# A change to a kernel

A Trainium2 kernel in Tile. Each change is traced through the code before it is run; then its result is given, and at the end why.

## The inputs

From the reference program:

~~~python
kernel_name = 'mk_adaln_d1_jaxref_r4_f4c4b8'
_drawn_inputs = setup_inputs
def setup_inputs(seed: int=0):
    np.random.seed(seed)
    _w = jnp.asarray
    def _L0_attn_setup():
        import jax, jax.numpy as jnp
        import numpy as np
        B, N, D_IN, D_OUT, H = (2, 512, 256, 256, 16)
        HEAD_DIM = D_OUT // H
        key = jax.random.key(seed)
        ks = jax.random.split(key, 8)
        s = 0.02
        return {'x': jax.random.normal(ks[0], (B, N, D_IN), dtype=jnp.float32), 'Wq': jax.random.normal(ks[1], (D_IN, D_OUT), dtype=jnp.float32) * s, 'Wk': jax.random.normal(ks[2], (D_IN, D_OUT), dtype=jnp.float32) * s, 'Wv': jax.random.normal(ks[3], (D_IN, D_OUT), dtype=jnp.float32) * s, 'Wo': jax.random.normal(ks[4], (D_OUT, D_OUT), dtype=jnp.float32) * s, 'bo': jnp.zeros((D_OUT,), dtype=jnp.float32), 'w': jax.random.uniform(ks[5], (H,), dtype=jnp.float32), 'v': jax.random.uniform(ks[6], (H,), dtype=jnp.float32)}
    _L0_attn_in = _L0_attn_setup()
    def _L0_ffn_setup():
        import jax, jax.numpy as jnp
        import numpy as np
        B, S, D = (4, 1024, 256)
        DD = 4 * D
        N_EXPERTS = 8
        CAPACITY = 1.0
        LN_EPS = 1e-05
        key = jax.random.key(seed)
        ks = jax.random.split(key, 8)
        s1 = 1.0 / np.sqrt(D)
        s2 = 1.0 / np.sqrt(DD)
        return {'x': jax.random.normal(ks[0], (B, S, D), jnp.float32), 'gate_w': jax.random.normal(ks[1], (N_EXPERTS, D), jnp.float32) * 0.02, 'ln_w': jnp.ones((D,), jnp.float32), 'ln_b': jnp.zeros((D,), jnp.float32), 'fc1s': jax.random.normal(ks[2], (N_EXPERTS, DD, D), jnp.float32) * s1, 'b1s': jax.random.normal(ks[3], (N_EXPERTS, DD), jnp.float32) * s1, 'fc2s': jax.random.normal(ks[4], (N_EXPERTS, D, DD), jnp.float32) * s2, 'b2s': jax.random.normal(ks[5], (N_EXPERTS, D), jnp.float32) * s2}
    _L0_ffn_in = _L0_ffn_setup()
    _L0_c = _w((lambda *s: np.random.randn(*s).astype(np.float32) * 0.05)(2, 256))
    _L0_wmod = _w((lambda *s: np.random.randn(*s).astype(np.float32) * 0.05)(256, 6 * 256) * 256 ** (-0.5))
    _d = {'L0_attn_x': _L0_attn_in['x'], 'L0_attn_Wq': _L0_attn_in['Wq'], 'L0_attn_Wk': _L0_attn_in['Wk'], 'L0_attn_Wv': _L0_attn_in['Wv'], 'L0_attn_Wo': _L0_attn_in['Wo'], 'L0_attn_bo': _L0_attn_in['bo'], 'L0_attn_w': _L0_attn_in['w'], 'L0_attn_v': _L0_attn_in['v'], 'L0_ffn_gate_w': _L0_ffn_in['gate_w'], 'L0_ffn_ln_w': _L0_ffn_in['ln_w'], 'L0_ffn_ln_b': _L0_ffn_in['ln_b'], 'L0_ffn_fc1s': _L0_ffn_in['fc1s'], 'L0_ffn_b1s': _L0_ffn_in['b1s'], 'L0_ffn_fc2s': _L0_ffn_in['fc2s'], 'L0_ffn_b2s': _L0_ffn_in['b2s'], 'L0_c': _L0_c, 'L0_wmod': _L0_wmod}
    _x0 = _d['L0_attn_x']
    _d['L0_attn_x'] = jax.random.normal(jax.random.fold_in(jax.random.key(seed), 1), (2, 2048, 256), dtype=_x0.dtype)
    del _x0
    return _d
def setup_inputs(seed=0):
    import zlib
    import numpy as np
    out = dict(_drawn_inputs(seed))
    spreads = {'L0_attn_bo': (0.0, 0.322), 'L0_ffn_ln_w': (1.0, 0.6), 'L0_ffn_ln_b': (0.0, 2.0)}
    factors = {'L0_attn_Wq': 8.0,
     'L0_attn_Wk': 8.0,
     'L0_attn_Wv': 8.0,
     'L0_attn_Wo': 8.0,
     'L0_attn_w': 8.0,
     'L0_attn_v': 8.0,
     'L0_ffn_b1s': 49.429,
     'L0_ffn_b2s': 64.0}
    for name, (base, spread) in spreads.items():
        noise = np.random.default_rng([zlib.crc32(name.encode()), seed]).standard_normal(out[name].shape)
        drawn = base * np.exp(spread * noise) if base else spread * noise
        out[name] = jnp.asarray(drawn.astype(out[name].dtype))
    for name, factor in factors.items():
        out[name] = (out[name] * factor).astype(out[name].dtype)
    return out
~~~

## The kernel

This version passes the check below. Parts that the changes do not touch are left out, as marked.

~~~python
from contextlib import ExitStack
import concourse.bass as bass
import concourse.tile as tile
from concourse import mybir
from concourse.bass import ds, ts
from concourse.masks import make_identity
from concourse._compat import with_exitstack
FP = mybir.dt.float32
BF = mybir.dt.bfloat16
HP = mybir.dt.float16
I32 = mybir.dt.int32
AF = mybir.ActivationFunctionType
# ... lines 13 to 16 left out
P = 128
B = 2
N = 2048
D = 256
H = 16
HD = D // H
RG = 4
HG = 2
VW = HD + 1
NQ = N // P
NT = B * NQ
NTOK = B * N
DC = D // P
E = 8
DF = 4 * D
FC = DF // P
CAP = NTOK // E
NS = CAP // P
# ... lines 35 to 38 left out
ZW = D + E
MASKED = -3.0e38
FAR = 1024.0
def bcast_rows(row: bass.AP, n: int) -> bass.AP:
    return row.rearrange("(o d) -> o d", o=1).broadcast_to([n, row.shape[0]])
def backwards(t: bass.AP, first: int, n: int) -> bass.AP:
    return bass.AP(tensor=t.tensor, offset=t.offset + first, ap=[list(t.ap[0]), [-1, n]])
def col(v: bass.AP) -> bass.AP:
# ... lines 47 to 52 stand in the diff
    def start(self):
        self.pe = self.dve = self.act = self.pool = 0.0
# ... lines 55 to 60 stand in the diff
        return self.next
    def two_banks(self) -> float:
        return sorted(self.free)[1]
    def mode(self, m: str):
        if m != self.now:
            self.pe += self.SWITCH
            self.now = m
    def scored(self, ns: list) -> float:
# ... lines 69 to 75 stand in the diff
        self.sc = self.dve - 30
# ... lines 77 to 101 stand in the diff
                self.free[self.next] = self.act + 100
        if dve:
# ... lines 104 to 109 stand in the diff
    tc: tile.TileContext,
    x: bass.AP,
    wq: bass.AP,
    wk: bass.AP,
    wv: bass.AP,
    wo: bass.AP,
# ... lines 116 to 125 left out
    cT: bass.AP,
    wmod: bass.AP,
    out: bass.AP,
):
# ... lines 130 to 132 left out
    cst = ctx.enter_context(tc.tile_pool(name="cst", bufs=1))
    dram = ctx.enter_context(tc.tile_pool(name="dram", bufs=1, space=DRAM))
    rhat_d = dram.tile([H, RW], FP, name="rhat_d")
    z_d = dram.tile([NTOK, ZW], FP, name="z_d")
    q_d = [[dram.tile([P, 512], FP, name=f"q_d_{b}_{i}") for i in range(HG * 4)] for b in range(B)]
    k_d = [[dram.tile([P, 512], FP, name=f"k_d_{b}_{i}") for i in range(HG * 4)] for b in range(B)]
    v_d = [[dram.tile([512, 8 * VW], FP, name=f"v_d_{b}_{i}") for i in range(HG * 4)] for b in range(B)]
    ident = cst.tile([P, P], FP, name="ident")
    make_identity(nc, ident)
# ... lines 142 to 145 left out
    gw_sb = cst.tile([P, DC, E], FP, name="gw_sb")
    lnw_sb = cst.tile([P, DC], FP, name="lnw_sb")
    lnb_sb = cst.tile([P, DC], FP, name="lnb_sb")
    modr = cst.tile([P, B, 4, D], FP, name="modr")
    modc = cst.tile([P, 2, DC, B], FP, name="modc")
    gabo = cst.tile([P, B, D], FP, name="gabo")
    logits = cst.tile([P, NT, E], FP, name="logits")
    actx = ctx.enter_context(ExitStack())
    aw = actx.enter_context(tc.tile_pool(name="aw", bufs=1))
    xin = actx.enter_context(tc.tile_pool(name="xin", bufs=2))
    stat = actx.enter_context(tc.tile_pool(name="stat", bufs=2))
    hTp = actx.enter_context(tc.tile_pool(name="hTp", bufs=1))
    ev_p = actx.enter_context(tc.tile_pool(name="ev_p", bufs=3))
    krp = actx.enter_context(tc.tile_pool(name="krp", bufs=2))
# ... lines 160 to 170 stand in the diff
    ps_sc = actx.enter_context(tc.tile_pool(name="ps_sc", bufs=1, space=PSUM))
    ps_tr = actx.enter_context(tc.tile_pool(name="ps_tr", bufs=1, space=PSUM))
    ps_av = actx.enter_context(tc.tile_pool(name="ps_av", bufs=1, space=PSUM))
    plan = Plan()
    def turned(shape: list, name: str):
        return ps_tr.tile(shape, FP, name=name, tag=f"tr{plan.bank()}")
    def rstd_of(dst: bass.AP, var: bass.AP, name: str):
        v = stat.tile(list(dst.shape), FP, name=f"rv_{name}", tag="rv")
        t = stat.tile(list(dst.shape), FP, name=f"rt_{name}", tag="rt")
        r = stat.tile(list(dst.shape), FP, name=f"rr_{name}", tag="rr")
        nc.gpsimd.tensor_scalar(v, var, EPS, None, ALU.add)
        nc.gpsimd.tensor_tensor(r, v, mhalf.broadcast_to(list(dst.shape)), ALU.pow)
        nc.gpsimd.tensor_tensor(t, r, r, ALU.mult)
        nc.gpsimd.tensor_tensor(t, t, v, ALU.mult)
        nc.gpsimd.tensor_scalar(t, t, -0.5, 1.5, ALU.mult, ALU.add)
        nc.gpsimd.tensor_tensor(dst, r, t, ALU.mult)
    def shift_of(rs: bass.AP, mean: bass.AP, name: str):
        nb = stat.tile(list(rs.shape), FP, name=f"nb_{name}", tag=f"nb{name[0]}")
        nc.gpsimd.tensor_tensor(nb, mean, rs, ALU.mult)
        nc.gpsimd.tensor_scalar(nb, nb, -1.0, None, ALU.mult)
        return nb
    wq_sb = aw.tile([P, DC, D], FP, name="wq_sb")
    wk_sb = aw.tile([P, DC, D], FP, name="wk_sb")
    wv_sb = aw.tile([P, DC, D], FP, name="wv_sb")
    wo_sb = aw.tile([P, B, HG, D], FP, name="wo_sb")
    cs = aw.tile([P, DC, B], FP, name="cs")
    wm = []
    def modulation(load_more):
        warm = stat.tile([P, 1], FP, name="warm")
        nc.scalar.activation(warm, mhalf, AF.Exp)
        ct = aw.tile([P, DC, B], FP, name="ct")
# ... lines 202 to 216 left out
        for i, (w, w_sb) in enumerate(((wq, wq_sb), (wk, wk_sb), (wv, wv_sb))):
# ... lines 218 to 225 left out
        nc.scalar.activation(sg, ct, AF.Exp, scale=-1.0)
# ... lines 227 to 235 left out
        row = aw.tile([P, 1], I32, name="row")
        nc.gpsimd.iota(row, pattern=[[0, 1]], base=0, channel_multiplier=1)
        nc.vector.tensor_scalar(row, row, P // H - 1, None, ALU.bitwise_and)
        first = aw.tile([P, 1], FP, name="first")
# ... lines 240 to 248 left out
        nc.scalar.activation(rd, dist, AF.Exp, bias=vw[:, 0:1], scale=negw)
# ... lines 250 to 256 left out
        nc.sync.dma_start(
            out=bass.AP(
                tensor=r.tensor, offset=r.offset + P - 1, ap=[[RW, H], [RC, P // H], [1, RC]]
# ... lines 260 to 262 left out
        pc = turned([P, 2 * DC, B], "pc")
        for m in range(2 * DC):
            for k in range(DC):
                nc.tensor.matmul(
                    pc[:, m, :], lhsT=wm[0][:, k, ts(m, P)], rhs=cs[:, k, :],
                    start=(k == 0), stop=(k == DC - 1),
                )
        nc.vector.tensor_copy(modc[:, 0, :, :], pc[:, 0:DC, :])
        nc.vector.tensor_scalar(modc[:, 1, :, :], pc[:, DC : 2 * DC, :], 1.0, None, ALU.add)
    def late_loads():
        for i in (1, 2):
            nc.sync.dma_start(
                out=wm[i], in_=wmod[:, ts(i, 512)].rearrange("(c p) f -> p c f", p=P)
            )
        for h in range(H):
            nc.sync.dma_start(out=wo_sb[ts(h % 8, HD), 1, h // 8, :], in_=wo[ds(32 * h, HD), :])
        nc.sync.dma_start(out=gw_sb, in_=gate_wT.rearrange("(c p) e -> p c e", p=P))
        nc.sync.dma_start(out=lnw_sb, in_=ln_w.rearrange("(c p) -> p c", p=P))
        nc.sync.dma_start(out=lnb_sb, in_=ln_b.rearrange("(c p) -> p c", p=P))
        for b in range(B):
            nc.sync.dma_start(out=gabo[:, b, :], in_=bcast_rows(bo, P))
    def gates(b: int):
        s = {}
        def spread():
# ... lines 287 to 301 stand in the diff
            nc.vector.tensor_scalar(sgn, g, 0.0, 2.0, ALU.is_ge, ALU.mult)
# ... lines 303 to 316 stand in the diff
        def load():
            s["x"] = xin.tile([P, 4, D], FP, name=f"xt_{u}", tag="xt")
# ... lines 319 to 348 stand in the diff
                nc.tensor.transpose(tr[:, k, :], s["x"][:, k, ts(f, P)], ident)
            nc.scalar.activation(
# ... lines 351 to 390 stand in the diff
            nc.sync.dma_start(
                out=inputs[b, h][0][ds(32 * r, HD), ts(c, 512)],
                in_=k_d[b][h // 8 * 4 + c][ts(h % 8, HD), :],
            )
    def values(b: int, h: int, c: int):
        nc.sync.dma_start(
            out=inputs[b, h][2][:, ts(c, 16 * VW)].rearrange("p (k f) -> p k f", f=4 * VW),
            in_=v_d[b][h // 8 * 4 + c][:, ts(h // 4 % 2, 4 * VW)].rearrange(
# ... lines 399 to 401 left out
    def head_inputs(b: int, h: int, chunks=range(4)):
        kr = krp.tile([P, N], FP, name=f"kr_{b}_{h}", tag="kr")
        tb = tabp.tile([P, N], FP, name=f"tb_{b}_{h}", tag="tab")
        row = rhat_d[h, :]
        nc.sync.dma_start(
            out=tb, in_=bass.AP(tensor=row.tensor, offset=row.offset, ap=[[1, P], [1, N]])
        )
        if h % 4 == 0:
            vg = vgp.tile([P, NQ * 4 * VW + HD], FP, name=f"vg_{b}_{h}", tag="vg")
            nc.gpsimd.memset(vg[:, NQ * 4 * VW :], 0.0)
# ... lines 412 to 418 left out
    def queries(at: int):
        if at >= B * H * 4:
            return
        b, h, c = at // (H * 4), at // 4 % H, at % 4
        qr = qrp.tile([P, 512], FP, name=f"qr_{b}_{h}_{c}", tag="qr")
        for r in range(RG):
            nc.sync.dma_start(
                out=qr[ds(32 * r, HD), :], in_=q_d[b][h // 8 * 4 + c][ts(h % 8, HD), :]
            )
        qrs[b, h, c] = qr
    def epilogue(b: int, g: int, cx, last: bool):
        u = f"{b}_{g}"
        s = {}
        _, sb, cb1, gb = (modr[:, b, i, :] for i in range(4))
        tt = nc.vector.tensor_tensor if last else nc.gpsimd.tensor_tensor
        def load():
            s["x1"] = ep.tile([P, 4, D], FP, name=f"x1_{u}", tag="x1")
            nc.sync.dma_start(
                out=s["x1"], in_=xr[ds(b * N + g * 512, 512), :].rearrange("(k p) d -> p k d", p=P)
            )
            for k in range(4):
                nc.gpsimd.tensor_tensor(s["x1"][:, k, :], s["x1"][:, k, :], gabo[:, b, :], ALU.add)
            s["mv2"] = stat.tile([P, 4, 2], FP, name=f"mv2_{u}", tag="mv2")
            s["mv3"] = stat.tile([P, 4, 2], FP, name=f"mv3_{u}", tag="mv3")
# ... lines 443 to 448 stand in the diff
                nc.tensor.transpose(tr[:, f, :], cx[:, 4 * g + k, ts(f, P)], ident)
# ... lines 450 to 472 stand in the diff
                h2, x1, AF.Identity, bias=s["nb2"][:, k : k + 1], scale=s["rs2"][:, k : k + 1]
            )
            plan.small(0, 380, 0)
            tt(h2, h2, cb1, ALU.mult)
            tt(h2, h2, sb, ALU.add)
            base = ep.tile([P, D], FP, name=f"base_{u}_{k}", tag="row", bufs=3)
# ... lines 479 to 495 stand in the diff
                nc.tensor.matmul(
                    pg, lhsT=s["hT2"][:, f, :], rhs=gw_sb[:, f, :],
# ... lines 498 to 507 stand in the diff
                z, s["h2"][:, k, :], AF.Identity, bias=s["nb3"][:, k : k + 1],
# ... lines 509 to 522 stand in the diff
    inputs = {}
    qrs = {}
    ctxs = {}
    groups = {}
    sums = {}
    queues = [[] for _ in range(RG)]
    order = []
    live = []
    turns = []
    closing = []
    dividing = []
    undivided = []
# ... lines 535 to 540 stand in the diff
        kr, tb, _ = inputs[b, h]
        qr = qrs[b, h, qs[0] // 4]
        sc = ps_sc.tile([P, RG, 512], FP, name=f"sc_{i}", tag="sc")
        s = sp.tile([P, N], FP, name=f"s_{i}", tag="s")
        m = stat.tile([P, 4], FP, name=f"m_{i}", tag="m", bufs=SB)
        at, spans = 0, []
        for q in qs:
            w = P * (q + 1) // RG
            for r in range(RG):
                nc.tensor.matmul(
                    sc[:, r, ds(at, w)],
                    lhsT=qr[ds(32 * r, HD), ts(q % 4, P)],
                    rhs=kr[ds(32 * r, HD), ts(r, w)],
                    start=True, stop=True,
                )
            spans.append((q, at, w))
            at += w
        for j, (q, at, w) in enumerate(spans):
            n = RG * w
            rev = bass.AP(
                tensor=tb.tensor, offset=tb.offset + n - 1, ap=[list(tb.ap[0]), [-w, RG], [-1, w]]
            )
            nc.vector.tensor_tensor_reduce(
                out=s[:, ds(RG * at, n)].rearrange("p (r w) -> p r w", w=w),
                in0=sc[:, :, ds(at, w)], in1=rev, scale=1.0, scalar=0.0,
                op0=ALU.mult, op1=ALU.max, accum_out=m[:, j : j + 1],
            )
        for j, (q, at, w) in enumerate(spans):
            n = RG * w
            nc.vector.tensor_scalar(
                s[:, ds(RG * at, n)], s[:, ds(RG * at, n)], 0.0, m[:, j : j + 1],
# ... lines 572 to 580 left out
        turns.append(dict(i=i, s=s, blocks=blocks, at=0, ready=ready))
        live_of = turns[-1]
        live_of["left"] = len(blocks)
    def turn(kn: int):
        u = turns[0]
        b, h, qs = units[u["i"]]
        k0 = u["at"]
        kn = min(kn, len(u["blocks"]) - k0)
        if k0 == 0:
            u["pt"] = ptp.tile([P, 16, P], FP, name=f"pt_{u['i']}", tag="pt")
            live.append(u)
        banks = plan.turned(kn)
        trs = [
            ps_tr.tile([P, 8, TR], FP, name=f"tr_{u['i']}_{k0}_{a}", tag=f"tr{banks[a]}")
            for a in range(TH)
        ]
        for k in range(kn):
            for a in range(TH):
                nc.tensor.transpose(
                    trs[a][:, k, :], u["s"][ts(a, TR), ts(k0 + k, P)], ident[ts(a, TR), ts(a, TR)]
                )
        for a in range(TH):
            nc.scalar.activation(
                u["pt"][:, ds(k0, kn), ts(a, TR)], trs[a][:, :kn, :], AF.Exp
            )
        for k in range(k0, k0 + kn):
            q, kt = u["blocks"][k]
            g = q // 4
            if (b, h, g) not in groups:
                grp = dict(left=sum(4 * g + j + 1 for j in range(4)), id=(b, h, g))
                grp["slot"] = len(groups) % RG
                groups[b, h, g] = grp
                order.append(grp)
            j = q % 4 if h % 2 == 0 else 3 - q % 4
            queues[j].append((groups[b, h, g], q, kt, u, k, plan.act))
        u["at"] += kn
        if u["at"] == len(u["blocks"]):
            turns.pop(0)
# ... lines 619 to 622 left out
    def products(n: int, part: bool):
        plan.mode("av")
        for _ in range(n):
            ok = heads_of(plan.pe)
            if not ok or (len(ok) < RG and not part):
                break
            full = False
            for j in ok:
                grp, q, kt, u, k, _ = queues[j].pop(0)
                b, h, g = grp["id"]
                nc.tensor.matmul(
                    avb[ds(32 * j, 32), grp["slot"], :],
                    lhsT=inputs[b, h][2][:, ds((4 * kt + h % 4) * VW, 32)], rhs=u["pt"][:, k, :],
# ... lines 636 to 640 left out
                grp["left"] -= 1
                if grp["left"] == 0:
                    order.remove(grp)
                    full = True
                    grp["sb"] = avp.tile([P, P], FP, name=f"avs_{b}_{h}_{g}", tag="avs", bufs=3)
                    closing.append(grp)
            plan.product()
            if full:
                nc.scalar.copy(closing[-1]["sb"], avb[:, closing[-1]["slot"], :])
                closing[-1]["ready"] = plan.gathered()
                break
# ... lines 652 to 658 stand in the diff
            while len(undivided) == CSB or len(undivided) == CSB - 1 and not may_divide():
# ... lines 660 to 666 stand in the diff
        plan.small(150, 220, 0)
        sums[b, h][1] += 1
        if h == H - 1:
            dividing.append((b, h, [g]))
# ... lines 671 to 677 stand in the diff
            undivided.remove((b, h))
        if h == 0:
            ctxs[b] = cxp.tile([P, NQ, D], FP, name=f"ctx_{b}", tag="ctx")
        cs = sums[b, h][0]
        rc = avp.tile([P, NQ], FP, name=f"rc_{b}_{h}_{gs[0]}", tag="rc")
        g0, gn = gs[0], len(gs)
        nc.vector.reciprocal(
            rc[:, 0 : 4 * gn].rearrange("p (q o) -> p q o", o=1),
            cs[:, ds(4 * g0, 4 * gn), HD:VW],
        )
        o = ctxs[b][:, ds(4 * g0, 4 * gn), ts(h, HD)].rearrange("p (g j) f -> p g j f", j=4)
        if h % 2:
            o = bass.AP(
                tensor=o.tensor, offset=o.offset + 3 * D,
                ap=[list(o.ap[0]), list(o.ap[1]), [-D, 4], list(o.ap[3])],
            )
        nc.vector.tensor_tensor(
            o, cs[:, ds(4 * g0, 4 * gn), 0:HD].rearrange("p (g j) f -> p g j f", j=4),
            rc[:, 0 : 4 * gn].rearrange("p (g j o) -> p g j o", j=4, o=1)
            .broadcast_to([P, gn, 4, HD]),
            ALU.mult,
        )
# ... lines 700 to 705 stand in the diff
            t = plan.pe
            s_at = None
            if i < len(units) and (not turns or turns[0]["i"] > i - SB):
                s_at = plan.sc
                if i < len(PACKS):
                    s_at = max(s_at, there[units[i][2][-1] // 4])
            t_at = None
# ... lines 713 to 719 stand in the diff
                av_at = max([plan.av] + [x[5] for x in heads]) if len(heads) == RG else max(
                    plan.av, min(x[5] for x in heads)
                )
            c_at = closing[0]["ready"] if closing else None
            ats = [a for a in (s_at, t_at, av_at, c_at) if a is not None]
            if not ats:
# ... lines 726 to 735 stand in the diff
                for w in behind.pop(i, []):
                    w()
                if qs[0] % 4 == 0:
                    queries((b * H + h) * 4 + qs[0] // 4 + 2)
                if qs == [4, 5]:
                    nh = b * H + h + 1
                    if nh < B * H:
                        head_inputs(*divmod(nh, H))
# ... lines 744 to 755 stand in the diff
            ):
                kn = 8
                if room < 8 * 54 + 100:
                    kn = max(4, int((room - 100) / 54))
                turn(kn)
            elif av_at is not None and av_at <= t:
                products(max(1, min(4, int((room - 95) / 218))), part)
            elif c_at is not None and c_at <= t:
# ... lines 764 to 792 stand in the diff
        chunk(1)
        behind = {0: [lambda: chunk(2)], 1: [lambda: chunk(3), after_chunks]}
        attention()
    actx.close()
    rt = ctx.enter_context(tc.tile_pool(name="rt", bufs=1))
    small = ctx.enter_context(tc.tile_pool(name="small", bufs=2))
    wp = ctx.enter_context(tc.tile_pool(name="wp", bufs=2))
    fp = ctx.enter_context(tc.tile_pool(name="fp", bufs=2))
    ps_r = ctx.enter_context(tc.tile_pool(name="ps_r", bufs=2, space=PSUM))
    ps_t = ctx.enter_context(tc.tile_pool(name="ps_t", bufs=2, space=PSUM))
    ps_h = ctx.enter_context(tc.tile_pool(name="ps_h", bufs=2, space=PSUM))
    ps_o = ctx.enter_context(tc.tile_pool(name="ps_o", bufs=2, space=PSUM))
    def weights(e: int):
        w1 = wp.tile([P, DC, DF], FP, name=f"w1_{e}", tag="w1")
        nc.sync.dma_start(out=w1, in_=fc1T[e].rearrange("(c p) f -> p c f", p=P))
        w2 = wp.tile([P, FC, D], FP, name=f"w2_{e}", tag="w2")
        nc.sync.dma_start(out=w2, in_=fc2T[e].rearrange("(c p) d -> p c d", p=P))
        b2b = wp.tile([P, D], FP, name=f"b2b_{e}", tag="b2b")
# ... lines 811 to 816 left out
    score = rt.tile([P, NT, E], FP, name="score")
    nc.vector.tensor_tensor(
        score, logits, red.rearrange("p (t o) -> p t o", o=1).broadcast_to([P, NT, E]), ALU.subtract
    )
    nc.scalar.activation(score, score, AF.Exp)
    nc.vector.tensor_reduce(red, score, AX.X, ALU.add)
# ... lines 823 to 852 left out
    SEG = 2 * E
# ... lines 854 to 887 left out
    run = rt.tile([P, SEG, NT], FP, name="run")
# ... lines 889 to 892 left out
    above = rt.tile([P, E, 1], FP, name="above")
# ... lines 894 to 903 left out
    slot = rt.tile([P, E, NT], FP, name="slot")
# ... lines 905 to 939 left out
    def expert(e: int, picked, w1, w2, b2b):
        idx, second, zs = picked
        yT = fp.tile([P, DC, CAP], FP, name=f"yT_{e}", tag="yT")
        for f in range(DC):
            tr = ps_t.tile([P, NS, P], FP, name=f"trf_{e}_{f}", tag="t")
# ... lines 945 to 950 left out
        hT = fp.tile([P, FC, CAP], FP, name=f"hT_{e}", tag="hT")
# ... lines 952 to 961 left out
        for s in range(NS):
# ... lines 963 to 966 left out
            gate = fp.tile([P, D], FP, name=f"gate_{e}_{s}", tag="gate")
# ... lines 968 to 971 left out
            po = ps_o.tile([P, D], FP, name=f"pof_{e}_{s}", tag="o")
            for f in range(FC):
                nc.tensor.matmul(
                    po, lhsT=hT[:, f, ts(s, P)], rhs=w2[:, f, :],
# ... lines 976 to 990 left out
    for e in range(E):
        now, w_now = picked, loaded
# ... lines 993 to 1000 left out
def kernel(**inputs):
# ... lines 1002 to 1026 left out
    for name, a in laid.items():
        a = np.ascontiguousarray(a)
        arrays[f"in_{name}_dram"] = a
        args.append(
            nc.dram_tensor(f"in_{name}_dram", a.shape, mybir.dt.from_np(a.dtype), kind="ExternalInput").ap()
        )
    args.append(nc.dram_tensor("out_0_dram", (B, N, D), FP, kind="ExternalOutput").ap())
# ... lines 1034 to 1037 left out
~~~

## The check

Each version is built for the chip and then run in the instruction-level simulator with its race detector on. The run must end, and the outputs must be finite and agree with the reference within bounds. A version can fail by a data race, a semaphore race, a deadlock, NaN or inf, wrong values, a read of memory that it has not written, or a refusal by the build. The simulator fills memory that was never written with NaN and refuses most reads of bytes that still belong to an earlier tile. Tile gives a tile its slot at its first write; tiles of one tag take their slots in the order in which the code first writes them, while other ready work may be reordered; a deadlock over slots is found when the kernel is built. The race detector takes semaphore waits and drains, with what follows from them, as order. Queue order serves between TensorE's matmuls and transposes, except in the row-tile case below; on another engine it does not order a compute instruction's write after an earlier compute instruction's read, whatever the distance. It also counts as data races, when nothing orders them, two engines on one PSUM bank and 32-partition quadrant, reads included; two matmuls from different row tiles of one tiling mode into one bank and quadrant; and two Pool instructions in which different Q7 cores both read or both write the same 16 partitions, the cores being counted from each operand's start partition. A wait on an engine's compute instruction covers its earlier compute instructions. Most reads of SBUF or PSUM bytes last written under another tensor's name are refused, padding included.

## Change 1, to the kernel above

~~~diff
--- before.py
+++ after.py
@@ -47,6 +47,8 @@
     return v.rearrange("(h o) -> h o", o=1)
 class Plan:
     SWITCH = 95
+    WINDOW = 3413
+    BUSY = 0.7
     def __init__(self):
         self.next = 0
         self.start()
@@ -55,6 +57,7 @@
         self.sc = self.av = 0.0
         self.free = [0.0, 0.0, 0.0]
         self.now = ""
+        self.log = []
     def bank(self) -> int:
         self.next = min(range(3), key=lambda i: self.free[i])
         self.free[self.next] = max(self.pe, self.free[self.next]) + 1
@@ -69,7 +72,7 @@
         self.mode("s")
         self.pe = max(self.pe, self.sc)
         for n in ns:
-            self.pe += max(0.417 * P * n, 4 * 54) + 30
+            self.run(max(0.417 * P * n, 4 * 54) + 30)
         self.dve = max(self.dve, self.pe + 130)
         for n in ns:
             self.dve += P * n / 0.96 + 190
@@ -77,25 +80,27 @@
         for n in ns:
             self.dve += P * n / 1.92 + 185
         self.pool = max(self.pool, self.dve) + 350 * len(ns)
-        return self.dve + 250
+        return self.dve + 150
     def turned(self, kn: int) -> list:
         self.mode("t")
         banks = sorted(range(3), key=lambda i: self.free[i])[:TH]
-        self.pe += 54 * kn + 50
+        self.run(54 * kn + 50)
         for a in banks:
             self.act = max(self.act + 10, self.pe + 130) + 61 * kn + 10
             self.free[a] = self.act + 150
         return banks
     def product(self):
-        self.pe = max(self.pe, self.av) + 218
+        self.pe = max(self.pe, self.av)
+        self.run(218)
     def gathered(self) -> float:
         self.act = max(self.act, self.pe + 150) + 250
         self.av = self.act + 100
         return self.av
-    def small(self, pe: float, act: float, dve: float):
+    def small(self, pe: float, act: float, dve: float) -> float:
         if pe:
-            self.mode("t")
-            self.pe += pe
+            self.mode("f")
+            self.pe = max(self.pe, self.free[self.next] - 1)
+            self.run(pe)
         if act:
             self.act = max(self.act, self.pe + 130) + act
             if pe:
@@ -104,6 +109,26 @@
             self.dve = max(self.dve, self.pe + 130) + dve if pe and not act else self.dve + dve
             if pe and not act:
                 self.free[self.next] = self.dve + 100
+        return (self.dve if dve else self.act if act else self.pe) + 150
+    def pooled(self, ns: float, start: float = 0.0) -> float:
+        self.pool = max(self.pool, start, self.dve if not start else 0.0) + ns
+        return self.pool + 150
+    def bank_free(self) -> float:
+        return min(self.free)
+    def run(self, ns: float):
+        self.log.append((self.pe, self.pe + ns))
+        self.pe += ns
+        while self.log and self.log[0][1] < self.pe - 2 * self.WINDOW:
+            self.log.pop(0)
+    def cold(self, gap: float) -> int:
+        end = self.pe + gap
+        busy = sum(max(0.0, b - max(a, end - self.WINDOW)) for a, b in self.log)
+        if self.bank_free() > self.pe + 50:
+            return 0
+        return int(min(self.BUSY * self.WINDOW - busy, gap - 150) / 109)
+    def warmed(self, n: int):
+        self.free[self.next] = self.pe + 1
+        self.run(109 * n)
 @with_exitstack
 def adaln_block_kernel(
     ctx: ExitStack,
@@ -160,11 +185,11 @@
     qrp = actx.enter_context(tc.tile_pool(name="qrp", bufs=3))
     vgp = actx.enter_context(tc.tile_pool(name="vgp", bufs=2))
     tabp = actx.enter_context(tc.tile_pool(name="tabp", bufs=2))
-    SB = 4
+    SB = 3
     sp = actx.enter_context(tc.tile_pool(name="sp", bufs=SB))
     PTB = 5
     ptp = actx.enter_context(tc.tile_pool(name="ptp", bufs=PTB))
-    CSB = 5
+    CSB = 9
     avp = actx.enter_context(tc.tile_pool(name="avp", bufs=2))
     cxp = actx.enter_context(tc.tile_pool(name="cxp", bufs=1))
     ep = actx.enter_context(tc.tile_pool(name="ep", bufs=2))
@@ -287,15 +312,16 @@
             s["c"] = ep.tile([P, DC, P], FP, name=f"csr_{b}", tag="cT")
             for k in range(DC):
                 nc.gpsimd.tensor_scalar(s["c"][:, k, :], ones_f, cs[:, k, b : b + 1], None, ALU.mult)
-        def half(i: int):
-            pr = turned([P, 512], f"pr_{b}_{i}")
+            return plan.pooled(1500)
+        def part(i: int):
+            pr = turned([P, P], f"pr_{b}_{i}")
             for k in range(DC):
                 nc.tensor.matmul(
-                    pr, lhsT=s["c"][:, k, :], rhs=wm[1 + i][:, k, :],
+                    pr, lhsT=s["c"][:, k, :], rhs=wm[1 + i // 4][:, k, ts(i % 4, P)],
                     start=(k == 0), stop=(k == DC - 1),
                 )
-            nc.scalar.copy(modr[:, b, 2 * i : 2 * i + 2, :].rearrange("p s d -> p (s d)"), pr)
-            plan.small(1750, 600, 0)
+            nc.scalar.copy(modr[:, b, i // 2, ts(i % 2, P)], pr)
+            return plan.small(427, 220, 0)
         def away(i: int):
             g = modr[:, b, i, :]
             sgn = ep.tile([P, D], FP, name=f"sgn_{b}_{i}", tag="row", bufs=3)
@@ -303,14 +329,18 @@
             nc.vector.scalar_tensor_tensor(g, g, -1.0, g, ALU.mult, ALU.max)
             nc.vector.tensor_scalar(g, g, 0.25, None, ALU.max)
             nc.vector.scalar_tensor_tensor(g, sgn, 1.0, g, ALU.subtract, ALU.mult)
-            plan.small(0, 0, 1600)
+            return plan.small(0, 0, 1600)
         def rest():
             nc.gpsimd.tensor_scalar(modr[:, b, 2, :], modr[:, b, 2, :], 1.0, None, ALU.add)
             ga = modr[:, b, 0, :]
             nc.gpsimd.tensor_tensor(gabo[:, b, :], gabo[:, b, :], ga, ALU.mult)
             for g in range(HG):
                 nc.gpsimd.tensor_tensor(wo_sb[:, b, g, :], wo_sb[:, 1, g, :], ga, ALU.mult)
-        return [spread, lambda: half(0), lambda: half(1), lambda: away(0), lambda: away(3), rest]
+            return plan.pooled(4000)
+        work = [("pool", 0, spread)]
+        work += [("pe", 427, lambda i=i: part(i)) for i in range(8)]
+        work += [("dve", 1600, lambda: away(0)), ("dve", 1600, lambda: away(3)), ("pool", 0, rest)]
+        return work
     def prologue(b: int, c: int, hT, first: bool):
         u = f"{b}_{c}"
         s = {}
@@ -319,30 +349,31 @@
             nc.sync.dma_start(
                 out=s["x"], in_=xr[ds(b * N + c * 512, 512), :].rearrange("(k p) d -> p k d", p=P)
             )
-        def stats():
             s["mv"] = stat.tile([P, 4, 2], FP, name=f"mv1_{u}", tag="mv1")
             s["rs"] = stat.tile([P, 4], FP, name=f"rs1_{u}", tag="rs1")
-            for k in range(4):
-                st = stat.tile([P, 6], FP, name=f"st1_{u}_{k}", tag="st")
-                nc.vector.bn_stats(st, s["x"][:, k, :])
-                nc.vector.bn_aggr(s["mv"][:, k, :], st)
+            return plan.pe + 6000
+        def stats(k: int):
+            st = stat.tile([P, 6], FP, name=f"st1_{u}_{k}", tag="st")
+            nc.vector.bn_stats(st, s["x"][:, k, :])
+            nc.vector.bn_aggr(s["mv"][:, k, :], st)
+            return plan.small(0, 0, 600)
+        def spread():
             rstd_of(s["rs"], s["mv"][:, :, 1], f"1_{u}")
             if not first:
                 s["nb"] = shift_of(s["rs"], s["mv"][:, :, 0], f"1_{u}")
-            plan.small(0, 0, 2400)
-        def apply():
-            for k in range(4):
-                x = s["x"][:, k, :]
-                if first:
-                    nc.vector.tensor_scalar(
-                        x, x, s["mv"][:, k, 0:1], s["rs"][:, k : k + 1], ALU.subtract, ALU.mult
-                    )
-                else:
-                    nc.scalar.activation(
-                        x, x, AF.Identity, bias=s["nb"][:, k : k + 1], scale=s["rs"][:, k : k + 1]
-                    )
-            plan.small(0, 0 if first else 1600, 1600 if first else 0)
             s["hT"] = hT if hT is not None else hTp.tile([P, DC, 512], FP, name=f"hT_{u}", tag="hT")
+            return plan.pooled(3500)
+        def apply(k: int):
+            x = s["x"][:, k, :]
+            if first:
+                nc.vector.tensor_scalar(
+                    x, x, s["mv"][:, k, 0:1], s["rs"][:, k : k + 1], ALU.subtract, ALU.mult
+                )
+                return plan.small(0, 0, 320)
+            nc.scalar.activation(
+                x, x, AF.Identity, bias=s["nb"][:, k : k + 1], scale=s["rs"][:, k : k + 1]
+            )
+            return plan.small(0, 380, 0)
         def turn(f: int):
             tr = turned([P, 4, P], f"tr1_{u}_{f}")
             for k in range(4):
@@ -351,40 +382,56 @@
                 s["hT"][:, f, :], tr.rearrange("p c t -> p (c t)"), AF.Identity,
                 bias=modc[:, 0, f, b : b + 1], scale=modc[:, 1, f, b : b + 1],
             )
-            plan.small(500, 600, 0)
-        def qk(g: int, w_sb, dst, tag: str):
-            pp = turned([P, 512], f"p{tag}_{u}_{g}")
+            return plan.small(436, 600, 0)
+        def qk(g: int, w_sb, dst, tag: str, parts: list):
+            n = len(parts) * P
+            pp = turned([P, n], f"p{tag}_{u}_{g}_{parts[0]}")
             for k in range(DC):
                 nc.tensor.matmul(
-                    pp, lhsT=w_sb[:, k, ts(g, P)], rhs=s["hT"][:, k, :],
+                    pp, lhsT=w_sb[:, k, ts(g, P)], rhs=s["hT"][:, k, ds(parts[0] * P, n)],
                     start=(k == 0), stop=(k == DC - 1),
                 )
-            t = ev_p.tile([P, 512], FP, name=f"{tag}_{u}_{g}", tag="qk")
-            nc.scalar.copy(t, pp)
-            nc.sync.dma_start(out=dst[b][g * 4 + c], in_=t)
-            plan.small(1750, 600, 0)
-        def val(g: int):
-            pv = turned([P, 4, P], f"pv_{u}_{g}")
-            for i in range(4):
+            if parts[0] == 0:
+                s[tag, g] = ev_p.tile([P, 512], FP, name=f"{tag}_{u}_{g}", tag="qk")
+            nc.scalar.copy(s[tag, g][:, ds(parts[0] * P, n)], pp)
+            if parts[-1] == 3:
+                nc.sync.dma_start(out=dst[b][g * 4 + c], in_=s[tag, g])
+            return plan.small(427 * len(parts), 120 + 120 * len(parts), 0)
+        def val(g: int, parts: list):
+            pv = turned([P, len(parts), P], f"pv_{u}_{g}_{parts[0]}")
+            for j, i in enumerate(parts):
                 for k in range(DC):
                     nc.tensor.matmul(
-                        pv[:, i, :], lhsT=s["hT"][:, k, ts(i, P)], rhs=wv_sb[:, k, ts(g, P)],
+                        pv[:, j, :], lhsT=s["hT"][:, k, ts(i, P)], rhs=wv_sb[:, k, ts(g, P)],
                         start=(k == 0), stop=(k == DC - 1),
                     )
-            vt = ev_p.tile([P, 4, 8, VW], FP, name=f"vt_{u}_{g}", tag="vt", bufs=2)
-            nc.gpsimd.memset(vt[:, :, :, HD:VW], 1.0)
-            nc.scalar.copy(vt[:, :, :, 0:HD], pv.rearrange("p k (h f) -> p k h f", f=HD))
-            nc.sync.dma_start(
-                out=v_d[b][g * 4 + c].rearrange("(k p) f -> p k f", p=P),
-                in_=vt.rearrange("p k h f -> p k (h f)"),
-            )
-            plan.small(1850, 600, 0)
-        work = [load, stats, apply]
-        work += [lambda f=f: turn(f) for f in range(DC)]
+            if parts[0] == 0:
+                vt = s["v", g] = ev_p.tile([P, 4, 8, VW], FP, name=f"vt_{u}_{g}", tag="vt", bufs=2)
+                nc.gpsimd.memset(vt[:, :, :, HD:VW], 1.0)
+            vt = s["v", g]
+            nc.scalar.copy(
+                vt[:, ds(parts[0], len(parts)), :, 0:HD],
+                pv.rearrange("p k (h f) -> p k h f", f=HD),
+            )
+            if parts[-1] == 3:
+                nc.sync.dma_start(
+                    out=v_d[b][g * 4 + c].rearrange("(k p) f -> p k f", p=P),
+                    in_=vt.rearrange("p k h f -> p k (h f)"),
+                )
+            return plan.small(427 * len(parts), 120 + 120 * len(parts), 0)
+        work = [("dma", 0, load)]
+        work += [("dve", 600, lambda k=k: stats(k)) for k in range(4)]
+        work += [("pool", 0, spread)]
+        work += [("dve" if first else "act", 380, lambda k=k: apply(k)) for k in range(4)]
+        work += [("pe", 436, lambda f=f: turn(f)) for f in range(DC)]
         for g in range(HG):
-            work.append(lambda g=g: qk(g, wk_sb, k_d, "k"))
-            work.append(lambda g=g: qk(g, wq_sb, q_d, "q"))
-            work.append(lambda g=g: val(g))
+            cuts = [[0, 1, 2, 3]] if first and g == 0 else [[i] for i in range(4)]
+            for one in (
+                lambda p, g=g: qk(g, wk_sb, k_d, "k", p),
+                lambda p, g=g: qk(g, wq_sb, q_d, "q", p),
+                lambda p, g=g: val(g, p),
+            ):
+                work += [("pe", 427 * len(p), lambda p=p, one=one: one(p)) for p in cuts]
         return work
     def keys(b: int, h: int, c: int):
         for r in range(RG):
@@ -443,6 +490,7 @@
             s["rs2"] = stat.tile([P, 4], FP, name=f"rs2_{u}", tag="rs2")
             s["rs3"] = stat.tile([P, 4], FP, name=f"rs3_{u}", tag="rs3")
             s["h2"] = ep.tile([P, 4, D], FP, name=f"h2_{u}", tag="h2", bufs=1)
+            return plan.pe
         def turn(k: int):
             tr = turned([P, HG, P], f"trc_{u}_{k}")
             for f in range(HG):
@@ -450,23 +498,36 @@
             s["cT"] = ep.tile([P, HG, P], FP, name=f"cT_{u}_{k}", tag="cT")
             nc.scalar.copy(s["cT"], tr)
             read[b] += 1
-            plan.small(280, 380, 0)
-        def project(k: int):
-            po = turned([P, D], f"po_{u}_{k}")
+            return plan.small(218, 380, 0)
+        def project(k: int, half: int):
+            n = D if last else P
+            po = turned([P, n], f"po_{u}_{k}_{half}")
             for f in range(HG):
                 nc.tensor.matmul(
-                    po, lhsT=s["cT"][:, f, :], rhs=wo_sb[:, b, f, :],
+                    po, lhsT=s["cT"][:, f, :], rhs=wo_sb[:, b, f, ds(half * P, n)],
                     start=(f == 0), stop=(f == HG - 1),
                 )
             x1 = s["x1"][:, k, :]
-            nc.vector.tensor_tensor(x1, po, x1, ALU.add)
+            if last:
+                nc.vector.tensor_tensor(x1, po, x1, ALU.add)
+                return plan.small(853, 0, 350)
+            if half == 0:
+                s["po"] = ep.tile([P, D], FP, name=f"pos_{u}_{k}", tag="row", bufs=3)
+            nc.scalar.copy(s["po"][:, ts(half, P)], po)
+            t = plan.small(427, 220, 0)
+            if half:
+                nc.gpsimd.tensor_tensor(x1, s["po"], x1, ALU.add)
+                return plan.pooled(900, t)
+            return t
+        def stats(k: int):
             st = stat.tile([P, 6], FP, name=f"st2_{u}_{k}", tag="st")
-            nc.vector.bn_stats(st, x1)
+            nc.vector.bn_stats(st, s["x1"][:, k, :])
             nc.vector.bn_aggr(s["mv2"][:, k, :], st)
-            if k == 3:
-                rstd_of(s["rs2"], s["mv2"][:, :, 1], f"2_{u}")
-                s["nb2"] = shift_of(s["rs2"], s["mv2"][:, :, 0], f"2_{u}")
-            plan.small(950, 0, 1050)
+            return plan.small(0, 0, 600)
+        def spread():
+            rstd_of(s["rs2"], s["mv2"][:, :, 1], f"2_{u}")
+            s["nb2"] = shift_of(s["rs2"], s["mv2"][:, :, 0], f"2_{u}")
+            return plan.pooled(3500)
         def modulate(k: int):
             x1, h2 = s["x1"][:, k, :], s["h2"][:, k, :]
             nc.scalar.activation(
@@ -479,17 +540,20 @@
             nc.gpsimd.tensor_tensor(base, h2, gb, ALU.mult)
             nc.gpsimd.tensor_tensor(base, base, x1, ALU.add)
             nc.sync.dma_start(out=outr[ds(b * N + (4 * g + k) * P, P), :], in_=base)
+            return plan.pooled(3200, plan.act)
+        def spread2(k: int):
+            st = stat.tile([P, 6], FP, name=f"st3_{u}_{k}", tag="st")
+            nc.vector.bn_stats(st, s["h2"][:, k, :])
+            nc.vector.bn_aggr(s["mv3"][:, k, :], st)
+            return plan.small(0, 0, 600)
         def score(k: int):
             h2 = s["h2"][:, k, :]
-            st = stat.tile([P, 6], FP, name=f"st3_{u}_{k}", tag="st")
-            nc.vector.bn_stats(st, h2)
-            nc.vector.bn_aggr(s["mv3"][:, k, :], st)
             tr = turned([P, DC, P], f"trg_{u}_{k}")
             for f in range(DC):
                 nc.tensor.transpose(tr[:, f, :], h2[:, ts(f, P)], ident)
             s["hT2"] = ep.tile([P, DC, P], FP, name=f"hT2_{u}_{k}", tag="cT")
             nc.scalar.copy(s["hT2"], tr)
-            plan.small(280, 380, 600)
+            return plan.small(218, 380, 0)
         def gate(k: int):
             pg = turned([P, E], f"pg_{u}_{k}")
             for f in range(DC):
@@ -498,10 +562,12 @@
                     start=(f == 0), stop=(f == DC - 1),
                 )
             nc.scalar.copy(logits[:, b * NQ + 4 * g + k, :], pg)
-            plan.small(450, 250, 0)
+            t = plan.small(200, 250, 0)
             if k == 3:
                 rstd_of(s["rs3"], s["mv3"][:, :, 1], f"3_{u}")
                 s["nb3"] = shift_of(s["rs3"], s["mv3"][:, :, 0], f"3_{u}")
+                return plan.pooled(3500)
+            return t
         def rows(k: int):
             z = ep.tile([P, D], FP, name=f"z_{u}_{k}", tag="row", bufs=3)
             nc.scalar.activation(
@@ -509,14 +575,21 @@
                 scale=s["rs3"][:, k : k + 1],
             )
             nc.sync.dma_start(out=z_d[ds(b * N + (4 * g + k) * P, P), 0:D], in_=z)
-            plan.small(0, 380, 0)
-        work = [load]
+            return plan.small(0, 380, 0)
+        work = [("dma", 0, load)]
         for k in range(4):
-            work += [lambda k=k: turn(k), lambda k=k: project(k)]
-        work += [lambda k=k: modulate(k) for k in range(4)]
+            work.append(("pe", 218, lambda k=k: turn(k)))
+            work += [
+                ("pe", 853 if last else 427, lambda k=k, i=i: project(k, i))
+                for i in range(1 if last else 2)
+            ]
+            work.append(("dve", 600, lambda k=k: stats(k)))
+        work += [("pool", 0, spread)]
+        work += [("act", 380, lambda k=k: modulate(k)) for k in range(4)]
         for k in range(4):
-            work += [lambda k=k: score(k), lambda k=k: gate(k)]
-        work += [lambda k=k: rows(k) for k in range(4)]
+            work.append(("dve", 600, lambda k=k: spread2(k)))
+            work += [("pe", 218, lambda k=k: score(k)), ("pe", 200, lambda k=k: gate(k))]
+        work += [("act", 380, lambda k=k: rows(k)) for k in range(4)]
         return work
     PACKS = [[0, 1, 2, 3], [4, 5], [6, 7]] + [[q] for q in range(8, NQ)]
     units = [(b, h, qs) for b in range(B) for h in range(H) for qs in PACKS]
@@ -535,6 +608,10 @@
     there = {}
     read = [0] * B
     fillers = []
+    held = [0]
+    past = [0.0]
+    due = [0, 1, 1e9]
+    serial = iter(range(1 << 20))
     avb = ps_av.tile([P, RG, P], FP, name="avb")
     def scores(i: int):
         b, h, qs = units[i]
@@ -652,7 +729,7 @@
     def close_group():
         grp = closing.pop(0)
         b, h, g = grp["id"]
-        plan.mode("t")
+        plan.mode("f")
         tr = turned([P, RG, 32], f"trs_{b}_{h}_{g}")
         nc.tensor.transpose(tr.rearrange("p j f -> p (j f)"), grp["sb"], ident)
         if (b, h) not in sums:
@@ -660,7 +737,7 @@
                 if dividing and may_divide():
                     divide()
                 else:
-                    fillers.pop(0)()
+                    filler()
             sums[b, h] = [avp.tile([P, NQ, VW], FP, name=f"cs_{b}_{h}", tag="cs", bufs=CSB), 0]
             undivided.append((b, h))
         nc.scalar.copy(sums[b, h][0][:, ts(g, 4), :], tr[:, :, 0:VW])
@@ -671,7 +748,7 @@
         elif sums[b, h][1] == 4:
             dividing.append((b, h, list(range(4))))
     def may_divide():
-        return bool(dividing) and (dividing[0][0] == 0 or read[0] == NQ)
+        return bool(dividing) and (not held[0] if dividing[0][0] == 0 else read[0] == NQ)
     def divide():
         b, h, gs = dividing.pop(0)
         if gs[-1] == 3:
@@ -700,6 +777,29 @@
         plan.small(0, 0, 200 + 150 * gn)
         if h == H - 1:
             fillers.extend(epilogue(b, gs[0], ctxs[b], b == B - 1))
+            more(max(turns[-1]["i"] if turns else 0, H * len(PACKS)), 8 * len(PACKS))
+    def filler():
+        kind, cost, fn = fillers.pop(0)
+        past[0] = fn() or 0.0
+    def fill(kinds, gap: float):
+        if not fillers or fillers[0][0] not in kinds:
+            return False
+        kind, cost, _ = fillers[0]
+        at = dict(pe=plan.pe, dve=plan.dve, act=plan.act, pool=plan.pool).get(kind, plan.pe)
+        if past[0] > max(at, plan.pe) or (kind == "pe" and plan.bank_free() > plan.pe + 100):
+            return False
+        if kind == "pe" and cost + (0 if plan.now == "f" else 95) > gap:
+            return False
+        filler()
+        return True
+    def warm(gap: float):
+        n = plan.cold(gap)
+        if n > 0:
+            tr = turned([P, 4, P], f"warm_{next(serial)}")
+            plan.mode("f")
+            for k in range(n):
+                nc.tensor.transpose(tr[:, k % 4, :], ident, ident)
+            plan.warmed(n)
     def attention():
         i = 0
         while i < len(units) or turns or any(queues) or closing or dividing or fillers:
@@ -713,7 +813,6 @@
             if turns and (turns[0]["at"] or len(live) < PTB):
                 t_at = max(turns[0]["ready"], plan.two_banks())
             part = i >= len(units) or len(live) >= PTB
-            n_av = min((len(q) for q in queues), default=0)
             av_at = None
             heads = [q[0] for q in queues if q and q[0][0] in order[:2]]
             if len(heads) == RG or (part and heads):
@@ -726,10 +825,17 @@
                 if may_divide():
                     divide()
                 elif fillers:
-                    fillers.pop(0)()
+                    filler()
                 continue
+            room = s_at - t if s_at is not None else 1e9
             if min(ats) > t:
-                plan.pe = t = min(ats)
+                gap = min(ats) - t
+                if fill(("pe",), room if late(i) else gap + 120):
+                    continue
+                if i > len(PACKS):
+                    warm(gap)
+                plan.pe = t = max(plan.pe, min(ats))
+                room = s_at - t if s_at is not None else 1e9
             if s_at is not None and s_at <= t + 60:
                 scores(i)
                 b, h, qs = units[i]
@@ -744,12 +850,15 @@
                 i += 1
                 if may_divide():
                     divide()
-                for _ in range(3 if b and read[0] < NQ else 1):
-                    if fillers:
-                        fillers.pop(0)()
+                n = 0
+                while n < 2 and fill(("dve", "act", "pool", "dma"), 0):
+                    n += 1
                 continue
-            room = (s_at - t if s_at is not None else 1e9)
-            if c_at is not None and c_at <= t and plan.now == "t":
+            if fill(("act", "pool", "dma"), 0):
+                continue
+            if late(i) and fill(("pe",), room - 50):
+                continue
+            if c_at is not None and c_at <= t and plan.now in ("t", "f"):
                 close_group()
             elif t_at is not None and t_at <= t and (
                 plan.act - t < 700 or av_at is None or av_at > t
@@ -764,29 +873,39 @@
                 close_group()
             else:
                 raise AssertionError("nothing to do")
+    def late(i: int):
+        i0, i1, n = due
+        return len(fillers) > n * max(0.0, i1 - i) / (i1 - i0)
+    def more(i: int, units_for: int):
+        due[:] = i, i + units_for, len(fillers)
     ENG = mybir.EngineType
     with tc.manual_schedule(engines={ENG.PE, ENG.DVE, ENG.Activation, ENG.Pool}):
         hT0 = cxp.tile([P, 4, DC, 512], FP, name="hT0", tag="ctx")
         ahead = [prologue(0, c, hT0[:, c, :, :], True) for c in range(4)]
         def chunk(c: int):
-            for w in ahead[c][1:8]:
+            for _, _, w in ahead[c][1:15]:
                 w()
             if c + 2 < 4:
-                ahead[c + 2][0]()
+                ahead[c + 2][0][2]()
             keys(0, 0, c)
             values(0, 0, c)
             if c < 2:
                 queries(c)
             there[c] = plan.act + 5000
-            fillers.extend(ahead[c][8:])
+            held[0] += len(ahead[c][15:])
+            fillers.extend((k, n, lambda w=w: later(w)) for k, n, w in ahead[c][15:])
+        def later(w):
+            held[0] -= 1
+            return w()
         def after_chunks():
             late_loads()
             for b in range(B):
                 fillers.extend(gates(b))
             for c in range(4):
                 fillers.extend(prologue(1, c, None, False))
-        ahead[0][0]()
-        modulation(ahead[1][0])
+            more(1, H * len(PACKS) - 16)
+        ahead[0][0][2]()
+        modulation(ahead[1][0][2])
         head_inputs(0, 0, [])
         plan.start()
         chunk(0)
~~~

### Trace

1. Hunks in order.
- `Plan`: new cost helpers (`run`, `cold`, `warmed`, `pooled`, `bank_free`); trace-time numbers only, but they choose tags `tr0..tr2` and issue order.
- `SB` 4→3 (tag `s`, tag `m`); `CSB` 5→9 (tag `cs`).
- `gates`: `half` becomes eight `part(i)`, PSUM `[P, P]`, writing `modr`.
- `prologue`: `stats`/`apply` split per k; `hT` allocated in `spread`; `qk`/`val` cut into 128-column parts, tiles kept in `s[tag, g]`.
- `epilogue`: `project` in halves through a new `pos` tile (tag `row`), Pool add; `stats`, `spread`, `spread2` split out.
- State `held`, `past`, `due`, `serial`.
- `close_group`, `may_divide`: `filler()`, guard on `held`.
- `filler`, `fill`, `warm` (dummy transposes into `tr*`), `late`, `more`.
- `attention`: fillers now issued by `fill`, conditional on plan times.
- `chunk`: slices `[1:15]`/`[15:]`, `later`, `more(1, ...)`.

2. `chunk` slices. With `first`: index 0 load, 1–4 stats, 5 spread, 6–9 apply, 10–11 turn, 12–14 k, q, v of g=0 uncut. `[1:15]` covers the same work as the old `[1:8]`; `[15:]` holds 12 items for g=1, so `held` totals 48.

3. `part(i)`. `modr[:, b, i // 2, ts(i % 2, P)]` from `wm[1 + i // 4][:, k, ts(i % 4, P)]`. i=0: row 0, columns 0–127, `wm[1]` 0–127. i=5: row 2, 128–255, `wm[2]` 128–255. i=7: row 3, 128–255, `wm[2]` 384–511. The old flat `(s d)` layout gives the same map, and each part has its own PSUM tile with `start=(k == 0)`.

4. `qk`/`val` parts. The tile is made at `parts[0] == 0`, filled over parts 0..3, stored at `parts[-1] == 3`. Fillers are a FIFO, so the four parts of one tile are written before the next `qk` tile is made. All 512 columns are written before the DMA.

5. `project`. Not last: `n = P`, halves 0 and 1 fill `s["po"]` in SBUF, which Pool adds into `x1`; Pool touches no PSUM. Last: `n = D`, half 0 only. Tag `row` (3 slots): `pos` lives over two adjacent fillers. Tag `cT`: `cT_k` is read by both halves before the next `turn`. `spread2(k)` precedes `score(k)`, so all four `mv3` columns are written before `gate(3)` reads them.

6. `warm`. Writes `tr[:, k % 4, :]` repeatedly on TensorE, never read, 2 KiB, one bank. Same engine and full-height tile, so queue order serves among them. Against a half-height transpose of `turn` into the same tag, the two are different tiles; the slot handover waits on release of the earlier tile's accessors. Different tiling modes are also outside the row-tile rule. No fault follows.

7. Space. Tag `s` loses 2048×4 = 8192 B; tag `cs` gains 4×16×17×4 = 4352 B. Net smaller.

8. `hT0` and `ctx_0` share tag `ctx`, one slot. `not held[0]` delays the first `divide` for b=0 until all 48 held readers of `hT0` are issued. `cs` slots: the `close_group` loop runs `filler()` when `undivided` reaches 8 and no divide is allowed; those fillers lower `held`, so it ends. For b=1 the same loop advances `read[0]` through epilogue fillers, all queued since every b=0 divide comes earlier in `dividing`.

9. Question: are DRAM tiles and other filler results written, in trace order, before reads issued from `attention`? Nothing forces it. `PACKS` has 3 + 8 = 11 units per head. `k_d[0][4+c]`, `v_d[0][4+c]` are read by `head_inputs(0, 8)`, traced at `qs == [4, 5]` of head 7, unit 78. `q_d[0][4]` is read by `queries` at head 7's chunk 2, near unit 80. `k_d[1][0..3]` are read by `head_inputs(1, 0)` at unit 15×11+1 = 166. The old code popped one filler per unit unconditionally; that guarantee is gone.

10. Counting fillers. After `after_chunks`: up to 48 held, gates 2×12 = 24, prologue(1, c) 1+4+1+4+2+24 = 36 each, 144. About 216. `more(1, 160)` sets `due = [1, 161, ~216]`, a pace of 1.35 per unit. On that line 48 items are done by unit 37, well before 78. A hard backstop also exists for part of it: head 8's `cs` forces `held` to zero, but that is after unit 78, so it does not close the head-8 read. For b=1, g=0 of chunk 3 ends 12 items before the end, about unit 152 on the line against 166: a margin of 14 units, about 19 items.

11. Does the pace hold? `fill(("pe",), ...)` needs `cost + 95 <= gap` (522 ns for a 427 item), or `cost <= gap` when `plan.now` is already `"f"`, `past[0]` elapsed and a free bank. When late it takes `room` or `room - 50`, the time until the next scores. Per unit with q=15, DVE is charged 128×16/0.96+190 and 128×16/1.92+185, about 3570 ns, while PE is charged about 880 for scores, 960 for transposes and 4×218 for products. After `scored`, `plan.sc` lies about 2400 ns past `plan.pe`, so `room` exceeds 522 after most units, and the late check stands before `turn` and `products`. Two PE items per unit fit (each held about 500 ns by `past`), above 1.35. Through `fill`, DVE items run only in the two slots after `scores`; 24 or so of them each stall the FIFO up to one unit. Loads stall by 6000 ns, about two units, four times; each `pooled(3500)` about one. These stalls total some 30–40 units, recoverable since non-late gaps also fill. The pace appears to hold, by estimate and not by a closing line. The body of `head_inputs` lines 412–418 is left out.

12. If it lagged, the load would be traced before the store, and read unwritten DRAM. That is possible, not shown.

13. Assertion path: `plan.pe = t = max(plan.pe, min(ats))` leaves at least one of the four times ≤ t. If only `t_at` is due, the `av_at is None or av_at > t` arm takes it. `warm` may take a bank after `t_at` was computed, which changes only cost; `plan.turned` picks the banks afresh. `i1 - i0` is 160 or 88, never zero.

14. End of loop: with `ats` empty, `filler()` runs unconditionally, so all epilogue work is issued. `SB = 3` matches the guard `turns[0]["i"] > i - SB`, which keeps at most three `s` tiles live. `ctx_1` is written only at `read[0] == NQ`, after the last reader of `ctx_0` is issued. `gabo`, `wo_sb`, `modr` are written by gates, ahead of epilogues in the FIFO.

15. Weighing. No fault is certain. The riskiest accesses are the `k_d[1]`/`v_d[1]` loads at unit 166, protected only by `late(i)` with `more(1, H * len(PACKS) - 16)`; steps 10–11 show margin. Next is slot order under `manual_schedule`, closed by `not held[0]` and the FIFO. The forecast is a pass, with an unwritten DRAM read as the main alternative.

Verdict before the run: it passes the check (chance of passing: 66 in 100).

### Result

The version deadlocked.

~~~text
DeadlockException: Deadlock detected!
Tile tb_1_10_21145 (needed by I-21146, InstDMACopy from kernel.py::453) is waiting for a slot of tag 'tab' of pool 'tabp' (bufs=2); all of that tag's slots are held by tb_1_8_19360, tb_1_9_20165.
Tile kr_1_10_21144 (needed by I-21147, InstDMACopy from kernel.py::438) is waiting for a slot of tag 'kr' of pool 'krp' (bufs=2); all of that tag's slots are held by kr_1_8_19359, kr_1_9_20164.
Tile x1_1_1_26726 (needed by I-26727, InstDMACopy from kernel.py::483) is waiting for a slot of tag 'x1' of pool 'ep' (bufs=2); all of that tag's slots are held by x1_0_3_20614, x1_1_0_26125.
Tile pg_0_2_0_20550 (needed by I-20551, InstMatmult from kernel.py::560) is waiting for a slot of tag 'tr0' of pool 'ps_tr' (bufs=1); all of that tag's slots are held by trs_1_8_0_20548.
Tile qr_1_9_2_21051 (needed by I-21052, InstDMACopy from kernel.py::472) is waiting for a slot of tag 'qr' of pool 'qrp' (bufs=3); all of that tag's slots are held by qr_1_8_3_20159, qr_1_9_0_20349, qr_1_9_1_20698.
If the tiles on a line above must be live at the same time, raise bufs= for their tag or give some of them another tag.
  line 1153, in kernel: with tile.TileContext(nc) as tc:
~~~

## Trying a fix

The fourth line decides: `pg_0_2_0` needs a slot of `tr0`, which `trs_1_8_0` holds. `close_group` creates `trs_1_8_0` and transposes into it, then runs the `while` loop before `nc.scalar.copy` reads it. For (1, 8), eight heads are undivided and `read[0]` is below `NQ`, so `filler()` issues `gate(0)`. `bank()` had marked the `trs` bank free at about `plan.pe + 1`, and hands it out again. `manual_schedule` then puts the copy of `pg` ahead of the copy that frees `trs`: a cycle. The other lines follow from the stall. The change's conditional `fill` left epilogue work for this old loop. The loop must finish before the tile exists; an extra PSUM slot would only hide an open tile. No other printed `turned` tile spans a filler.

~~~diff
--- before.py
+++ after.py
@@ -730,7 +730,4 @@
         grp = closing.pop(0)
         b, h, g = grp["id"]
-        plan.mode("f")
-        tr = turned([P, RG, 32], f"trs_{b}_{h}_{g}")
-        nc.tensor.transpose(tr.rearrange("p j f -> p (j f)"), grp["sb"], ident)
         if (b, h) not in sums:
             while len(undivided) == CSB or len(undivided) == CSB - 1 and not may_divide():
@@ -741,4 +738,7 @@
             sums[b, h] = [avp.tile([P, NQ, VW], FP, name=f"cs_{b}_{h}", tag="cs", bufs=CSB), 0]
             undivided.append((b, h))
+        plan.mode("f")
+        tr = turned([P, RG, 32], f"trs_{b}_{h}_{g}")
+        nc.tensor.transpose(tr.rearrange("p j f -> p (j f)"), grp["sb"], ident)
         nc.scalar.copy(sums[b, h][0][:, ts(g, 4), :], tr[:, :, 0:VW])
         plan.small(150, 220, 0)
~~~

Every filler of the loop now allocates and reads its PSUM tile before `trs` is created, so the copy that frees `trs` follows its transpose directly. No space is added; `grp["sb"]` merely stays live over the loop, and no new `avs` tile is created there. Planned times shift slightly. The main remaining risk is step 12: the message shows epilogue work behind its pace, so a prologue store for batch 1 could also trail its load. Chance of passing: 66 in 100.

The patched version passed the check.

The pass confirms that `close_group` was the fault and that no second one stops the check; the patched version was not run on a chip. The patch cures the fault, with no added wait and nothing of the change undone; it gives up only a transpose issued before the loop. One correction: "an extra PSUM slot would only hide an open tile"; none fits, since `sc` takes four banks, the `tr` tags three and `avb` one.

## Why change 1 failed

The rule comes from the code and the message: a one-slot tag must not be taken again between a tile's write and its read, when the read is ordered behind the new tile's own work.

What protected the lines before the change was, by inference, only the pace at which the fillers were popped; no order of the lines did. In batch 1 the original popped three fillers per unit while `read[0] < NQ`, so the loop likely found no such filler to run.

On a chip. The build stops while the instructions are being ordered, so no program exists and nothing reaches a chip.

The trace in hindsight. Step 8 visited the loop and asked only whether it ends: "For b=1 the same loop advances `read[0]` through epilogue fillers". It assumed that fillers are safe to issue there, although the diff shows `tr` written above `filler()` and read below it.

No step counted the epilogue pace. Batch 0 has 4 × 38 = 152 items, and `read[0] == NQ` needs item 128. `gate(0)` of group 2 is item 101, reached only at head 8, where the 88-unit allowance ends. Step 11's "The pace appears to hold" covered the held, gate and prologue items alone; its "24 or so" DVE items are 20 (16 `stats`, 4 `away`). Step 13's "`i1 - i0` is 160 or 88" leaves out the initial `due = [0, 1, 1e9]`, where the difference is 1; it is still never zero.

Step 15's main risk, the DRAM loads traced before their stores, rests on pacing that the patched version keeps, and that version passed. Its next claim, that slot order is "closed by `not held[0]` and the FIFO", was false: neither keeps a filler run inside `close_group` from taking the bank of the unread `trs` tile.

To carry over. When a change alters when queued work is issued in a hand-ordered schedule, find each call that drains the queue between a tile's first write and its last read, and check whether the drained work can need the slot that the tile still holds.
